# A change to a kernel

A Trainium2 kernel in raw Bass. Each change is traced through the code before it is run; then its result is given, and at the end why.

## The inputs

From the reference program:

~~~python
kernel_name = 'mk_decoder_preln_d2_seqx_r8_54b733'
~~~

The reference program's inputs, by name, type and shape:

~~~text
x: float32 [64, 64, 128]
ctx_1024: float32 [64, 64, 128]
mask_1x1xSxS2_bk0: bool [1, 1, 64, 64]
L0_attn_w_dw: float32 [128, 3]
L0_attn_w_pw: float32 [128, 128]
L0_attn_w_qkv: float32 [384, 128]
L0_attn_w_o: float32 [128, 128]
L0_attn_w_gate: float32 [128, 128]
L0_attn_b_gate: float32 [128]
L0_attn_ln_g: float32 [128]
L0_attn_ln_b: float32 [128]
L0_attn_w_moe_gate: float32 [4, 128]
L0_attn_w1: float32 [4, 512, 128]
L0_attn_b1: float32 [4, 512]
L0_attn_w2: float32 [4, 128, 512]
L0_attn_b2: float32 [4, 128]
L0_xattn_g1: float32 [128]
L0_xattn_b1: float32 [128]
L0_xattn_g2: float32 [128]
L0_xattn_b2: float32 [128]
L0_xattn_Wq: float32 [128, 1024]
L0_xattn_Wkv: float32 [128, 2048]
L0_xattn_Wout: float32 [1024, 128]
L0_ffn_router_w: float32 [8, 128]
L0_ffn_rg: float32 [8, 128, 512]
L0_ffn_ru: float32 [8, 128, 512]
L0_ffn_rd: float32 [8, 512, 128]
L0_ffn_sg: float32 [128, 1024]
L0_ffn_su: float32 [128, 1024]
L0_ffn_sd: float32 [1024, 128]
L1_attn_Wq: float32 [128, 128]
L1_attn_bq: float32 [128]
L1_attn_Wk: float32 [128, 128]
L1_attn_bk: float32 [128]
L1_attn_Wv: float32 [128, 128]
L1_attn_bv: float32 [128]
L1_attn_Wo: float32 [128, 128]
L1_attn_bo: float32 [128]
L1_xattn_Wq: float32 [128, 1024]
L1_xattn_Wk: float32 [128, 1024]
L1_xattn_Wv: float32 [128, 1024]
L1_xattn_Wo: float32 [1024, 128]
L1_xattn_rel_bias: float32 [16, 32]
L1_ffn_router_w: float32 [8, 128]
L1_ffn_router_b: float32 [8]
L1_ffn_expert_w: float32 [8, 128, 128]
L1_ffn_expert_b: float32 [8, 128]
~~~

## The kernel

This version passes the check below. Parts that the changes do not touch are left out, as marked.

~~~python
from contextlib import ExitStack
import concourse.bass as bass
from concourse import mybir
import numpy as np
F32 = mybir.dt.float32
U32 = mybir.dt.uint32
U8 = mybir.dt.uint8
ALU = mybir.AluOpType
ACT = mybir.ActivationFunctionType
AX = mybir.AxisListType
P = 128
D = 128
SEQ = 64
# ... lines 14 to 19 left out
N = GT * P
H = 16
HP = H // 2
DH0 = D // H
DHX = 64
# ... lines 25 to 45 left out
def over(ap, axis, count):
    shape = list(ap.shape)
    return ap.unsqueeze(axis).broadcast_to(shape[:axis] + [count] + shape[axis:])
# ... lines 49 to 57 left out
        self.stats = sem(name + "_stats")
        self.var = sem(name + "_var")
        self.rstd = sem(name + "_rstd")
        self.normed = sem(name + "_normed")
def step_of(g, d):
    return g, d
def count(step, per, extra):
    g, d = step
    return per * g + (per * d + extra)
def reach(engine, sem, value):
    if not isinstance(value, int) or value > 0:
        engine.wait_ge(sem, value)
def run_steps(engine, steps, body, depth=2, lead=1):
# ... lines 71 to 79 left out
def is_first(step):
    return isinstance(step[0], int) and step[1] == 0
def later(step, n):
    return step_of(step[0], step[1] + n)
def norm_stats(dve, m, step, src, sem, count_of_norms, before, tiles=2):
    total = tiles * count_of_norms
# ... lines 86 to 93 left out
def norm_root(pool, m, step, sem, count_of_norms, before, tiles=2):
    pool.wait_ge(sem.var, count(step, count_of_norms, before + 1))
    pool.tensor_tensor(m.rstd[:, 0:tiles], m.var_eps[:, 0:tiles], m.minus_half[:, 0:tiles], ALU.pow).then_inc(sem.rstd, 1)
def norm_apply(dve, m, step, src, dst, sem, count_of_norms, before, tiles=2):
# ... lines 98 to 104 left out
    l.NORMS = 3
    l.FOLDS = 4
    def sb(name, shape):
        return ctx.enter_context(nc.sbuf_tensor("xa_" + name, shape, F32))
    def sem(name):
        return stage_semaphore(nc, m, "xa_" + name)
    l.cn = sb("cn", [P, 2, D])
    l.xn = sb("xn", [P, 2, D])
    l.lat = sb("lat", [P, 2, D])
    l.kvT = sb("kvT", [P, 2, l.SB, 2 * SEQ])
    l.ln = NormSemaphores(sem, "ln")
# ... lines 116 to 142 left out
    NS = 2 * P
# ... lines 144 to 160 left out
        def sb(name, shape):
            return ctx.enter_context(nc.sbuf_tensor("la_" + name, shape, F32))
        def sem(name):
            return stage_semaphore(nc, m, "la_" + name)
        xn = sb("xn", [P, GT, D])
# ... lines 166 to 181 left out
        attnT = sb("attnT", [P, N])
# ... lines 183 to 187 left out
        top = sb("top", [P, GT])
# ... lines 189 to 197 left out
        ln = NormSemaphores(sem, "ln")
# ... lines 199 to 212 left out
        exp_ready = sem("exp_ready")
# ... lines 214 to 218 left out
        inverse_ready = sem("inverse_ready")
        kpar_ready = sem("kpar_ready")
        qpairs_ready = sem("qpairs_ready")
        scores_done = sem("scores_done")
        scores_ready = sem("scores_ready")
        num_done = sem("num_done")
        attn_ready = sem("attn_ready")
        gate_done = sem("gate_done")
        gate_ready = sem("gate_ready")
        out_done = sem("out_done")
# ... lines 229 to 684 left out
    STEPS = TILES // 2
    SB = 2 * P // SEQ
    NS = 2 * P
    KEYS = 2 * SEQ
    UNITS = 8
    UP = HP // 2
    PROJ = HP
    NORMS = 3
    LEAD = 2
    LAG = 2
    with ExitStack() as ctx:
        def sb(name, shape):
            return ctx.enter_context(nc.sbuf_tensor("xa_" + name, shape, F32))
        def sem(name):
            return stage_semaphore(nc, m, "xa_" + name)
        qk_fold, vo_fold = latent.qk_fold, latent.vo_fold
        cn, xn, lat, kvT = latent.cn, latent.xn, latent.lat, latent.kvT
# ... lines 702 to 704 left out
        qT = sb("qT", [P, 2, SB, H, SEQ])
        probs = sb("probs", [P, 4, UP, KEYS])
        probsT = sb("probsT", [P, 2, UP * P])
        top = sb("top", [P, 4, UP])
        total = sb("total", [P, 4, UP])
        attnT = sb("attnT", [P, 2, H, P])
        bank = m.bank
        TURN_BANK, ATTN_BANK, OUT_BANK, PROJ_BANK, IN_BANK = 2, 3, 4, 5, 7
        ln, kv_turned, kvT_ready = latent.ln, latent.kv_turned, latent.kvT_ready
# ... lines 714 to 716 left out
        proj_done = sem("proj_done")
        q_ready = sem("q_ready")
        scores_done = sem("scores_done")
        top_ready = sem("top_ready")
        less_top = sem("less_top")
        exp_ready = sem("exp_ready")
        sum_ready = sem("sum_ready")
        inverse_ready = sem("inverse_ready")
        probs_ready = sem("probs_ready")
        probs_turned = sem("probs_turned")
        probsT_ready = sem("probsT_ready")
        attn_done = sem("attn_done")
        attn_ready = sem("attn_ready")
        out_done = sem("out_done")
        x_added = sem("x_added")
# ... lines 732 to 736 left out
        def exists(step):
            return not isinstance(step[0], int) or step[0] + step[1] >= 0
        def unit(u):
            n = u % UNITS
            return n // 2, n % 2
# ... lines 742 to 774 left out
                def turn(step, u):
                    reach(pe, probs_ready, count(step, UNITS, u + 1))
                    reach(pe, probsT_ready, count(step, UNITS, u))
                    for n in range(UP):
                        mm = pe.transpose(bank(TURN_BANK)[:, P * n:P * n + P], probs[:, u % 4, n, :], w["ident"][:])
                    mm.then_inc(probs_turned, 1)
# ... lines 781 to 834 left out
                def copy(step, k, n):
                    act.wait_ge(proj_done, count(step, PROJ, n + 1))
                    act.activation(qT[:, k, :, 2 * n:2 * n + 2, :].rearrange("p s a q -> p a s q"),
                                   bank(PROJ_BANK + n % 2).rearrange("p (a s q) -> p a s q", a=2, q=SEQ), ACT.Copy)\
                        .then_inc(q_ready, 1)
# ... lines 840 to 964 left out
    UNITS = FS * GROUPS
# ... lines 966 to 969 left out
        def sb(name, shape, dtype=F32):
            return ctx.enter_context(nc.sbuf_tensor("rt_" + name, shape, dtype))
        def sem(name):
            return stage_semaphore(nc, m, "rt_" + name)
# ... lines 974 to 978 left out
        top = sb("top", [P, T])
        ranked = sb("ranked", [P, 2, T])
        pair_sum = sb("pair_sum", [P, T])
        first = sb("first", [P, T])
        equal = sb("equal", [P, E1, T])
        chosen = sb("chosen", [P, 2, E1, T])
        mask = sb("mask", [P, E1, T])
        summed = sb("summed", [P, E1, T])
# ... lines 987 to 994 left out
        bank = m.bank
# ... lines 996 to 999 left out
        ln = NormSemaphores(sem, "ln")
# ... lines 1001 to 1009 left out
        exp_ready = sem("exp_ready")
# ... lines 1011 to 1277 left out
def run_experts(nc, m):
    HALF = CAP // 2
    UNITS = 2 * FR
    PARTS = 3
    w = m.w
    with ExitStack() as ctx:
        def sb(name, shape):
            return ctx.enter_context(nc.sbuf_tensor("ex_" + name, shape, F32))
        def sem(name):
            return stage_semaphore(nc, m, "ex_" + name)
# ... lines 1288 to 1294 left out
        bank = m.bank
# ... lines 1296 to 1311 left out
        with nc.Block(no_gpsimd_drain=True) as block:
# ... lines 1313 to 1321 left out
            def _(pe):
# ... lines 1323 to 1335 left out
                def body(e, k, ahead):
# ... lines 1337 to 1339 left out
                    for n in range(UNITS):
                        half, f = n // FR, n % FR
# ... lines 1342 to 1398 left out
            def _(dve):
                def body(e, k, ahead):
                    if ahead < 0:
                        return
                    for n in range(UNITS):
                        half, f = n // FR, n % FR
# ... lines 1405 to 1408 left out
def slot_tiles(rows, e):
    return rows.rearrange("(e c p) d -> e p c d", c=CT, p=P)[bass.ds(e, 1)].rearrange("e p c d -> p (e c) d")
def biased_buffers(nc, m, ctx):
    b = Shared()
    INNER_TILES = 2
    def sb(name, shape, dtype=F32):
# ... lines 1415 to 1421 stand in the diff
    b.qT = [sb("qT_even", [P, H, P])]
    b.kT = [sb("kT_even", [P, H, P])]
    b.v = [sb("v_even", [P, INNER_TILES, INNER])]
    b.ln = NormSemaphores(sem, "ln")
    b.bias_ready = sem("bias_ready")
    b.in_turned = sem("in_turned")
    b.in_ready = sem("in_ready")
    b.proj_done = sem("proj_done")
    b.proj_even = sem("proj_even")
    b.proj_odd = sem("proj_odd")
    b.proj_banks = (6, 2)
    return b
def causal_attention(nc, m, biased):
    w = m.w
    STEPS = TILES // 2
    NS = 2 * P
    SB = NS // SEQ
    UNITS = 2
# ... lines 1440 to 1442 left out
    J = H // 4
# ... lines 1444 to 1447 left out
    with ExitStack() as ctx:
        def sb(name, shape):
            return ctx.enter_context(nc.sbuf_tensor("ca_" + name, shape, F32))
        def sem(name):
            return stage_semaphore(nc, m, "ca_" + name)
# ... lines 1453 to 1455 left out
        xn = sb("xn", [P, 2, D])
# ... lines 1457 to 1462 left out
        probs = sb("probs", [P, 2, 2 * HP, SEQ])
        probsT = sb("probsT", [P, 2, 2, J, P])
        top = sb("top", [P, 2, 2 * HP])
        rden = sb("rden", [P, NS])
        attnT = sb("attnT", [P, NS])
        mask_bits = ctx.enter_context(nc.sbuf_tensor("ca_mask_bits", [P, SEQ], U8))
        mask = sb("mask", [P, SEQ])
        hidden = sb("hidden", [P, SEQ])
        bank = m.bank
        TURN_BANK, ATTN_BANK, QK_BANK, ROW_BANK = 4, 5, 6, 7
        ln = NormSemaphores(sem, "ln")
# ... lines 1474 to 1490 left out
        scores_done = sem("scores_done")
        top_ready = sem("top_ready")
        less_top = sem("less_top")
        exp_ready = sem("exp_ready")
        probs_turned = sem("probs_turned")
        probsT_ready = sem("probsT_ready")
        attn_done = sem("attn_done")
        inverse_ready = sem("inverse_ready")
        attn_ready = sem("attn_ready")
        out_done = sem("out_done")
        x_added = sem("x_added")
        loaded_mask = sem("loaded_mask")
        bias_step = sem("bias_step")
# ... lines 1504 to 1521 left out
        with nc.Block() as block:
# ... lines 1523 to 1762 left out
                def exp(step, u):
                    act.wait_ge(less_top, count(step, UNITS, u + 1))
                    act.activation(probs[:, u], probs[:, u], ACT.Exp, scale=float(DH0) ** -0.5).then_inc(exp_ready, 1)
# ... lines 1766 to 1819 left out
            def _(pool):
# ... lines 1821 to 1847 left out
                for step in range(4, STEPS):
                    pool.wait_ge(ln.normed, 2 * step)
# ... lines 1850 to 1854 left out
            def _(dve):
# ... lines 1856 to 1861 left out
                def next_normed(first):
                    reach(dve, biased.in_turned, first)
                    norm_apply(dve, m, step_of(0, first), next_tile(first), lambda t: biased.xn[:, t, :], biased.ln, 1, 0, NEXT_NORMS)
                def copy_next_q(n):
                    dve.wait_ge(biased.proj_done, n + 1)
                    dve.tensor_copy(next_q(n), next_q_bank(n)).then_inc(biased.proj_odd, 1 if n < 2 else 5)
                def scale_mask():
                    dve.wait_ge(loaded_mask, 32)
# ... lines 1870 to 1881 stand in the diff
                    norm_stats(dve, m, step, row(step), ln, 1, 0)
                def normed(step):
                    reach(dve, hT_turned, count(step, 1, 0))
                    norm_apply(dve, m, step, row(step), lambda t: xn[:, t, :], ln, 1, 0)
                def softmax(step, u):
                    def by_quarter(ap):
                        return ap.rearrange("p (g n) k -> p g n k", g=QUARTERS)
                    scores = m.ps[:, 0:QUARTERS, 0:NS].rearrange("p g (n k) -> p g n k", k=SEQ)
                    dve.wait_ge(scores_done, count(step, UNITS, u + 1))
                    dve.tensor_reduce(top[:, u].rearrange("p (g n) -> p g n", g=QUARTERS), scores, AX.X, ALU.max).then_inc(top_ready, 1)
                    reach(dve, probs_turned, count(step, 2 * UNITS, 2 * u - 2))
                    dve.wait_ge(top_ready, count(step, UNITS, u + 1))
                    dve.tensor_tensor(by_quarter(probs[:, u]), scores, by_quarter(over(top[:, u], 2, SEQ)), ALU.subtract)\
                        .then_inc(less_top, 1)
                def normalise(step, k):
                    dve.wait_ge(attn_done, count(step, UNITS, UNITS))
                    dve.reciprocal(rden[:], bank(ATTN_BANK)[:, NS:]).then_inc(inverse_ready, 1)
                    dve.wait_ge(inverse_ready, count(step, 1, 1))
                    dve.tensor_tensor(attnT[:], bank(ATTN_BANK)[:, 0:NS], rden[:], ALU.mult).then_inc(attn_ready, 1)
                def add(step):
                    dve.wait_ge(out_done, count(step, 1, 1))
                    out = m.X[:, bass.ds(count(step, 2, 0), 2), :]
                    dve.tensor_tensor(out, bank(ROW_BANK)[:, 0:NS].rearrange("p (t n) -> p t n", n=P), out, ALU.add)\
                        .then_inc(x_added, 1)
                def body(step, k, ahead):
                    here, before = ahead >= 0, has(step, 1)
# ... lines 1908 to 1944 left out
                for first in range(2):
                    stats(step_of(0, first))
                    normed(step_of(0, first))
                run_steps(dve, STEPS, body, DEPTH, LEAD)
                dve.wait_ge(x_added, STEPS)
def biased_attention(nc, m, b, route):
    w = m.w
    STEPS = TILES // 2
    NS = 2 * P
# ... lines 1954 to 1961 stand in the diff
    with ExitStack() as ctx:
        def sb(name, shape, dtype=F32):
# ... lines 1964 to 1970 stand in the diff
        kT = b.kT + [sb("kT_odd", [P, H, P])]
        v = b.v + [sb("v_odd", [P, 2, INNER])]
        probs = sb("probs", [P, 4, UH, 2, SEQ])
        probsT = sb("probsT", [P, 2, UH, P])
        top = sb("top", [P, 4, 2 * UH])
        total = sb("total", [P, 4, 2 * UH])
        attnT = sb("attnT", [P, 2, HP, P])
        bank = m.bank
        TURN_BANK, ATTN_BANK, OUT_BANK = 7, 3, 5
        ln, bias_ready, in_turned, in_ready = b.ln, b.bias_ready, b.in_turned, b.in_ready
# ... lines 1981 to 1987 stand in the diff
        exp_ready = sem("exp_ready")
        sum_ready = sem("sum_ready")
        inverse_ready = sem("inverse_ready")
        probs_ready = sem("probs_ready")
        probs_turned = sem("probs_turned")
        probsT_ready = sem("probsT_ready")
        attn_done = sem("attn_done")
        attn_ready = sem("attn_ready")
        out_done = sem("out_done")
        x_added = sem("x_added")
        top_turned = sem("top_turned")
        topT_ready = sem("topT_ready")
        topT_kept = sem("topT_kept")
# ... lines 2001 to 2022 stand in the diff
                pe.wait_ge(m.loaded_biased, 32)
                pe.wait_ge(m.loaded_top, 16)
                def turn_inputs(step):
                    pe.wait_ge(ln.normed, count(step, NORMS, NORMS))
                    pe.wait_ge(rows_ready, count(step, 1, -1))
                    copied(pe, step, -2)
                    for n, src in enumerate((xn, rows)):
                        for t in range(2):
# ... lines 2031 to 2086 stand in the diff
                        mm = pe.matmul(bank(OUT_BANK)[:, P * t:P * t + P], attnT[:, t, hp, :], w["bo1"][:, hp, :],
                                       start=(hp == 0), stop=(hp == HP - 1))
                    mm.then_inc(out_done, 1)
                def turn_top(top):
                    without_inputs = max(top[0] + top[1] + LAG + 2 - STEPS, 0)
                    pe.wait_ge(ln.normed, count(top, NORMS, NORMS * (LAG + 3) - 2) - 2 * without_inputs)
                    reach(pe, top_logits_ready, count(top, 1, 0))
                    for t in range(2):
                        mm = pe.transpose(bank(OUT_BANK)[:, NS + P * t:NS + P * t + P], xn[:, 2 + t, :], w["ident"][:])
                    mm.then_inc(top_turned, 1)
                def top_logits(top):
                    pe.wait_ge(topT_ready, count(top, 1, 1))
                    for t in range(2):
                        mm = pe.matmul(bank(OUT_BANK)[:, NS + E1 * t:NS + E1 * t + E1],
                                       topT[:, t, :], w["router1"][:], start=True, stop=True)
# ... lines 2102 to 2136 stand in the diff
            def _(act):
                def inputs(step):
# ... lines 2139 to 2186 stand in the diff
                pool.wait_ge(m.loaded_ctx, 16)
                def input_rows(step):
                    reach(pool, in_turned, count(step, 1, 0))
                    pool.tensor_copy(rows[:], m.C[:, bass.ds(count(step, 2, 0), 2), :]).then_inc(rows_ready, 1)
                def keep_top(top):
                    pool.wait_ge(topT_ready, count(top, 1, 1))
# ... lines 2193 to 2230 stand in the diff
                        if isinstance(step[0], int):
                            src = step_of(0, min(max(src[0] + src[1], 0), STEPS - 1))
                        return m.X[:, bass.ds(count(src, 2, t % 2), 1), :]
                    return tile
                def stats(step):
                    top = later(step, -2 - LAG)
                    if exists(top):
                        dve.wait_ge(x_added, count(top, 1, 1))
                    norm_stats(dve, m, step, row(step), ln, 1, 0, NORMS)
                def normed(step, tiles):
# ... lines 2241 to 2326 stand in the diff
    w = m.w
    r = Shared()
    PARTS = (slice(0, TILES - GT), slice(TILES - GT, TILES))
    def sb(name, shape):
        return ctx.enter_context(nc.sbuf_tensor("te_" + name, shape, F32))
    prob = sb("prob", [P, TILES, E1])
    top = sb("top", [P, TILES])
    total = sb("total", [P, TILES])
    first = sb("first", [P, TILES])
# ... lines 2336 to 2338 left out
    r.exp_ready = stage_semaphore(nc, m, "te_exp_ready")
    r.ROUTED = 10
    def less_top(dve, part):
        at, done = PARTS[part], r.ROUTED * part
        dve.tensor_reduce(top[:, at], m.top_logits[:, at], AX.X, ALU.max).then_inc(r.routed, 1)
        dve.wait_ge(r.routed, done + 1)
        dve.tensor_tensor(prob[:, at], m.top_logits[:, at], over(top[:, at], 2, E1), ALU.subtract).then_inc(r.routed, 1)
    def exponentials(act, part):
        at = PARTS[part]
        act.wait_ge(r.routed, r.ROUTED * part + 2)
        act.activation(prob[:, at], prob[:, at], ACT.Exp).then_inc(r.exp_ready, 1)
    def choose(dve, part):
        at, done = PARTS[part], r.ROUTED * part
# ... lines 2352 to 2369 left out
    r.less_top, r.exponentials, r.choose = less_top, exponentials, choose
    return r
def top_expert(nc, m, route):
# ... lines 2373 to 2377 left out
    with ExitStack() as ctx:
        def sb(name, shape, dtype=F32):
            return ctx.enter_context(nc.sbuf_tensor("te_" + name, shape, dtype))
        def sem(name):
            return stage_semaphore(nc, m, "te_" + name)
# ... lines 2383 to 2385 left out
        summed = sb("summed", [P, 2, D])
        parts = sb("parts", [P, 2, E1, D])
        bank = m.bank
        BIAS_BANK = 6
        ln = NormSemaphores(sem, "ln")
# ... lines 2391 to 2576 left out
def decoder(nc, dram, out):
    with ExitStack() as ctx:
# ... lines 2579 to 2581 left out
        def sb(name, shape, dtype=F32):
            return ctx.enter_context(nc.sbuf_tensor(name, shape, dtype))
        def sem(name):
            return ctx.enter_context(nc.semaphore(name))
        m.X = sb("X", [P, TILES, D])
        m.C = sb("C", [P, TILES, D])
        m.ps = ctx.enter_context(nc.psum_tensor("ps", [P, 8, 512], F32))
        m.bank = lambda n: m.ps[:, n, :]
# ... lines 2590 to 2595 left out
        m.bias_values = sb("bias_values", [P, SEQ * HP])
# ... lines 2597 to 2599 left out
        m.top_logits = sb("top_logits", [P, TILES, E1])
# ... lines 2601 to 2668 left out
        route = top_route(nc, m, ctx)
# ... lines 2670 to 2782 left out
~~~

## The check

Each version is built for the chip and then run in the instruction-level simulator with its race detector on. The run must end, and the outputs must be finite and agree with the reference within bounds. A version can fail by a data race, a semaphore race, a deadlock, NaN or inf, wrong values, a read of memory that it has not written, or a refusal by the build. The simulator fills memory that was never written with NaN and refuses most reads of bytes that still belong to an earlier tile.

## Change 1, to the kernel above

~~~diff
--- before.py
+++ after.py
@@ -1415,7 +1415,6 @@
         return ctx.enter_context(nc.sbuf_tensor("ba_" + name, shape, dtype))
     def sem(name):
         return stage_semaphore(nc, m, "ba_" + name)
-    b.scaled_mask = sb("scaled_mask", [P, SEQ])
     b.bias = sb("bias", [P, HP, SEQ])
     b.xn = sb("xn", [P, 4, D])
     b.inT = sb("inT", [P, 2, 2 * P])
@@ -1870,12 +1869,11 @@
                     dve.tensor_copy(mask[:], mask_bits[:]).then_inc(bias_step, 1)
                     dve.wait_ge(bias_step, 1)
                     dve.tensor_scalar(hidden[:], mask[:], 1.0, -LOWEST, ALU.subtract, ALU.mult).then_inc(bias_step, 1)
-                    dve.tensor_scalar(biased.scaled_mask[:], mask[:], DHX ** -0.5, None, ALU.mult).then_inc(bias_step, 1)
                 def mask_bias():
                     dve.wait_ge(bias_loaded, 32)
-                    dve.tensor_tensor(biased.bias[:], m.bias_values[:].rearrange("p (h k) -> p h k", h=HP), over(mask[:], 1, HP),
-                                      ALU.mult).then_inc(bias_step, 1)
-                    dve.wait_ge(bias_step, 4)
+                    dve.scalar_tensor_tensor(out=biased.bias[:], in0=m.bias_values[:].rearrange("p (h k) -> p h k", h=HP),
+                                             scalar=DHX ** 0.5, in1=over(mask[:], 1, HP), op0=ALU.mult, op1=ALU.mult).then_inc(bias_step, 1)
+                    dve.wait_ge(bias_step, 3)
                     dve.tensor_tensor(biased.bias[:], biased.bias[:], over(hidden[:], 1, HP), ALU.add).then_inc(biased.bias_ready, 1)
                 def stats(step):
                     dve.wait_ge(combined, count(step, ADDS, ADDS))
@@ -1954,8 +1952,8 @@
     UNITS = 4
     UH = HP // 2
     PROJ = 12
+    HEADS_PROJ = 8
     COPIES = PROJ // 2
-    PER_SLOT = PROJ // UNITS
     NORMS = 4
     LEAD = 3
     LAG = 2
@@ -1964,7 +1962,7 @@
             return ctx.enter_context(nc.sbuf_tensor("ba_" + name, shape, dtype))
         def sem(name):
             return stage_semaphore(nc, m, "ba_" + name)
-        scaled_mask, bias, xn, inT = b.scaled_mask, b.bias, b.xn, b.inT
+        bias, xn, inT = b.bias, b.xn, b.inT
         topT = sb("topT", [P, 2, P])
         rows = sb("rows", [P, 2, D])
         qT = b.qT + [sb("qT_odd", [P, H, P])]
@@ -1981,7 +1979,6 @@
         proj_done, proj_even, proj_odd = b.proj_done, b.proj_even, b.proj_odd
         rows_ready = sem("rows_ready")
         scores_done = sem("scores_done")
-        masked = sem("masked")
         biased = sem("biased")
         top_ready = sem("top_ready")
         less_top = sem("less_top")
@@ -2001,22 +1998,18 @@
         keep_begun = sem("keep_begun")
         top_logits_done = sem("top_logits_done")
         top_logits_ready = sem("top_logits_ready")
-        def unit(u):
-            return u % UNITS // 2, u % 2
         def copied(engine, step, n):
             reach(engine, (proj_even, proj_odd)[n % 2], count(step, COPIES, n // 2 + 1))
         def projected(k, n):
-            if n < 8:
+            if n < HEADS_PROJ:
                 return (qT, kT)[n // 4][k][:, 4 * (n % 4):4 * (n % 4) + 4, :].rearrange("p h n -> p (h n)")
-            return v[k][:, (n - 8) // 2, N * (n % 2):N * (n % 2 + 1)]
+            return v[k][:, (n - HEADS_PROJ) // 2, N * (n % 2):N * (n % 2 + 1)]
         def proj_bank(n):
             return bank(b.proj_banks[n % 2])
         def exists(step):
             return not isinstance(step[0], int) or step[0] + step[1] >= 0
         def by_head(u):
             return probs[:, u % 4].rearrange("p h b k -> p (h b) k")
-        def softmax_late(step, ahead, s):
-            return not (s == 0 and is_first(step)) and (ahead >= 1 or ahead == 0 and s == 0)
         with nc.Block() as block:
             @block.tensor
             def _(pe):
@@ -2031,56 +2024,59 @@
                             mm = pe.transpose(proj_bank(0)[:, NS * n + P * t:NS * n + P * t + P], src[:, t, :],
                                               w["ident"][:])
                     mm.then_inc(in_turned, 1)
-                def projection(step, n):
+                def project_heads(step, n):
                     if n == 0:
                         pe.wait_ge(in_ready, count(step, 1, 1))
                     copied(pe, step, n - 2)
-                    if n < 8:
-                        tokens = inT[:, n // 4, :].rearrange("p (t b q) -> p b t q", t=2, b=2)
-                        for h in range(4):
-                            at = DHX * (4 * (n % 4) + h)
+                    tokens = inT[:, n // 4, :].rearrange("p (t b q) -> p b t q", t=2, b=2)
+                    for h in range(4):
+                        at = DHX * (4 * (n % 4) + h)
+                        for seq in range(2):
+                            mm = pe.matmul(proj_bank(n)[SEQ * seq:SEQ * seq + SEQ, P * h:P * h + P],
+                                           (w["bq"], w["bk"])[n // 4][:, at:at + DHX], tokens[:, seq], start=True, stop=True)
+                    mm.then_inc(proj_done, 1)
+                def project_values(step, n):
+                    copied(pe, step, n - 2)
+                    t = (n - HEADS_PROJ) // 2
+                    pe.matmul(proj_bank(n), inT[:, 1, P * t:P * t + P], w["bv1"][:, N * (n % 2):N * (n % 2 + 1)],
+                              start=True, stop=True).then_inc(proj_done, 1)
+                def score(step, k, t):
+                    copied(pe, step, HEADS_PROJ - 2)
+                    copied(pe, step, HEADS_PROJ - 1)
+                    reach(pe, biased, count(step, UNITS, 2 * t))
+                    at = slice(SEQ * t, SEQ * t + SEQ)
+                    for half in range(2):
+                        for n in range(UH * half, UH * half + UH):
                             for seq in range(2):
-                                mm = pe.matmul(proj_bank(n)[SEQ * seq:SEQ * seq + SEQ, P * h:P * h + P],
-                                               (w["bq"], w["bk"])[n // 4][:, at:at + DHX], tokens[:, seq], start=True, stop=True)
-                    else:
-                        t = (n - 8) // 2
-                        mm = pe.matmul(proj_bank(n), inT[:, 1, P * t:P * t + P], w["bv1"][:, N * (n % 2):N * (n % 2 + 1)],
-                                       start=True, stop=True)
-                    mm.then_inc(proj_done, 1)
-                def score(k, u):
-                    t, half = unit(u)
-                    at = slice(SEQ * t, SEQ * t + SEQ)
-                    for n in range(UH):
-                        for seq in range(2):
-                            part = slice(SEQ * seq, SEQ * seq + SEQ)
-                            for par in range(2):
-                                head = 2 * (UH * half + n) + par
-                                mm = pe.matmul(bank(seq)[SEQ * par:SEQ * par + SEQ, SEQ * n:SEQ * n + SEQ],
-                                               qT[k][part, head, at], kT[k][part, head, at], start=True, stop=True)
-                    mm.then_inc(scores_done, 1)
-                def turn(step, u):
-                    reach(pe, probs_ready, count(step, UNITS, u + 1))
-                    reach(pe, probsT_ready, count(step, UNITS, u))
-                    for n in range(UH):
-                        mm = pe.transpose(bank(TURN_BANK)[:, P * n:P * n + P],
-                                          probs[:, u % 4, n].rearrange("p b k -> p (b k)"), w["ident"][:])
-                    mm.then_inc(probs_turned, 1)
-                def attend(k, u):
-                    t, half = unit(u)
-                    for n in range(UH):
+                                part = slice(SEQ * seq, SEQ * seq + SEQ)
+                                for par in range(2):
+                                    mm = pe.matmul(bank(seq)[SEQ * par:SEQ * par + SEQ, SEQ * n:SEQ * n + SEQ],
+                                                   qT[k][part, 2 * n + par, at], kT[k][part, 2 * n + par, at],
+                                                   start=True, stop=True)
+                        mm.then_inc(scores_done, 1)
+                def attend(step, k, t):
+                    copied(pe, step, PROJ - 2)
+                    copied(pe, step, PROJ - 1)
+                    pe.wait_ge(probsT_ready, count(step, UNITS, 2 * t + 2))
+                    reach(pe, attn_ready, count(step, 2, t))
+                    for n in range(HP):
                         for par in range(2):
-                            head = 2 * (UH * half + n) + par
+                            head = 2 * n + par
                             for seq in range(2):
                                 part = slice(SEQ * seq, SEQ * seq + SEQ)
                                 mm = pe.matmul(bank(ATTN_BANK + seq)[DHX * par:DHX * par + DHX, SEQ * n:SEQ * n + SEQ],
                                                v[k][part, t, DHX * head:DHX * head + DHX],
-                                               probsT[part, u % 2, n, SEQ * par:SEQ * par + SEQ], start=True, stop=True)
+                                               probsT[part, n // UH, n % UH, SEQ * par:SEQ * par + SEQ], start=True, stop=True)
                     mm.then_inc(attn_done, 1)
-                def attendable(step, u):
-                    pe.wait_ge(probsT_ready, count(step, UNITS, u + 1))
-                    reach(pe, attn_ready, count(step, UNITS, u))
+                def turn(step, u):
+                    pe.wait_ge(probs_ready, count(step, UNITS, u + 1))
+                    reach(pe, probsT_ready, count(step, UNITS, u))
+                    for n in range(UH):
+                        mm = pe.transpose(bank(TURN_BANK)[:, P * n:P * n + P],
+                                          probs[:, u, n].rearrange("p b k -> p (b k)"), w["ident"][:])
+                    mm.then_inc(probs_turned, 1)
                 def project(step, t):
-                    pe.wait_ge(attn_ready, count(step, UNITS, 2 * t + 2))
+                    pe.wait_ge(attn_ready, count(step, 2, t + 1))
                     if t == 0:
                         reach(pe, x_added, count(step, 1, 0))
                     for hp in range(HP):
@@ -2102,35 +2098,40 @@
                     mm.then_inc(top_logits_done, 1)
                 def body(step, k, ahead):
                     here, before = ahead >= 0, not is_first(step)
-                    top = later(step, -LAG)
-                    for s in range(UNITS):
-                        if s == 3 and exists(top):
-                            turn_top(top)
-                        if ahead >= 1:
-                            for n in range(PER_SLOT):
-                                projection(later(step, 1), PER_SLOT * s + n)
-                        if s == 0 and ahead == 0:
-                            copied(pe, step, PROJ - 2)
-                            copied(pe, step, PROJ - 1)
-                        if ahead == 0:
-                            reach(pe, masked, count(step, UNITS, s))
-                            score(k, s)
-                        if before and s % 2:
-                            if s == 3 and exists(top):
-                                pe.wait_ge(topT_ready, count(top, 1, 1))
-                            project(later(step, -1), s // 2)
-                        if s == 3 and exists(top):
-                            top_logits(top)
-                        if here and s >= 2 or before and s < 2:
-                            turn(step, s - 2)
-                        if s == UNITS - 1 and ahead >= 2:
-                            turn_inputs(later(step, 2))
-                        if ahead >= 1:
-                            reach(pe, masked, count(step, UNITS, s))
-                            score(k, s)
-                        if here and s >= 3 or before and s < 3:
-                            attendable(step, s - 3)
-                            attend(k if s >= 3 else 1 - k, s - 3)
+                    top, last, coming = later(step, -LAG), later(step, -1), later(step, 1)
+                    if here:
+                        score(step, k, 0)
+                    if before:
+                        attend(last, 1 - k, 0)
+                    if ahead >= 1:
+                        for n in range(HEADS_PROJ):
+                            project_heads(coming, n)
+                    if before:
+                        turn(last, 2)
+                        project(last, 0)
+                        turn(last, 3)
+                    if here:
+                        score(step, k, 1)
+                    if before:
+                        attend(last, 1 - k, 1)
+                    if here:
+                        turn(step, 0)
+                    if ahead >= 1:
+                        project_values(coming, HEADS_PROJ)
+                        project_values(coming, HEADS_PROJ + 1)
+                    if here:
+                        turn(step, 1)
+                    if exists(top):
+                        turn_top(top)
+                    if before:
+                        project(last, 1)
+                    if ahead >= 1:
+                        project_values(coming, HEADS_PROJ + 2)
+                        project_values(coming, HEADS_PROJ + 3)
+                    if exists(top):
+                        top_logits(top)
+                    if ahead >= 2:
+                        turn_inputs(later(step, 2))
                 for n in range(STEPS + 1):
                     body(step_of(0, n), n % 2, min(2, STEPS - 1 - n))
             @block.scalar
@@ -2139,48 +2140,62 @@
                     act.wait_ge(in_turned, count(step, 1, 1))
                     act.activation(inT[:].rearrange("p a n -> p (a n)"), proj_bank(0), ACT.Copy).then_inc(in_ready, 1)
                 def copy(step, k, n):
-                    if n % 2 == 0:
-                        act.wait_ge(proj_done, count(step, PROJ, n + 1))
-                        act.activation(projected(k, n), proj_bank(n), ACT.Copy).then_inc(proj_even, 1)
+                    act.wait_ge(proj_done, count(step, PROJ, n + 1))
+                    act.activation(projected(k, n), proj_bank(n), ACT.Copy).then_inc(proj_even, 1)
                 def exp(step, u):
                     act.wait_ge(less_top, count(step, UNITS, u + 1))
-                    act.activation(probs[:, u % 4], probs[:, u % 4], ACT.Exp).then_inc(exp_ready, 1)
+                    act.activation(probs[:, u], probs[:, u], ACT.Exp, scale=DHX ** -0.5).then_inc(exp_ready, 1)
+                def copy_turned(step, u):
+                    act.wait_ge(probs_turned, count(step, UNITS, u + 1))
+                    reach(act, attn_done, count(step, 2, u // 2))
+                    act.activation(probsT[:, u % 2].rearrange("p a n -> p (a n)"), bank(TURN_BANK), ACT.Copy)\
+                        .then_inc(probsT_ready, 1)
+                def copy_attended(step, t):
+                    act.wait_ge(attn_done, count(step, 2, t + 1))
+                    reach(act, out_done, count(step, 2, t - 1))
+                    act.activation(attnT[:, t].rearrange("p h (b q) -> p b h q", q=SEQ),
+                                   m.ps[:, ATTN_BANK:ATTN_BANK + 2, :].rearrange("p b (h q) -> p b h q", q=SEQ),
+                                   ACT.Copy).then_inc(attn_ready, 1)
                 def top_rows(top):
                     act.wait_ge(top_turned, count(top, 1, 1))
                     reach(act, topT_kept, count(top, 1, 0))
                     act.activation(topT[:], tiles_of(bank(OUT_BANK)[:, NS:]), ACT.Copy).then_inc(topT_ready, 1)
                 def body(step, k, ahead):
                     here, before = ahead >= 0, not is_first(step)
-                    top = later(step, -LAG)
-                    for s in range(UNITS):
-                        if s == 3 and exists(top):
-                            top_rows(top)
-                        if ahead >= 1:
-                            for n in range(PER_SLOT):
-                                copy(later(step, 1), 1 - k, PER_SLOT * s + n)
-                        if softmax_late(step, ahead, s):
-                            exp(step, s - 1)
-                        if s == 2 and ahead < 0:
-                            route.exponentials(act, 0)
-                        if here and s >= 2 or before and s < 2:
-                            u = s - 2
-                            act.wait_ge(probs_turned, count(step, UNITS, u + 1))
-                            reach(act, attn_done, count(step, UNITS, u - 1))
-                            act.activation(probsT[:, u % 2].rearrange("p a n -> p (a n)"), bank(TURN_BANK), ACT.Copy)\
-                                .then_inc(probsT_ready, 1)
-                        if s == UNITS - 1 and ahead >= 2:
-                            inputs(later(step, 2))
-                        if here and s >= 3 or before and s < 3:
-                            u = s - 3
-                            t, half = unit(u)
-                            act.wait_ge(attn_done, count(step, UNITS, u + 1))
-                            if half == 0:
-                                reach(act, out_done, count(later(step, 0 if u >= 0 else -1), 2, t - 1))
-                            act.activation(attnT[:, t, UH * half:UH * half + UH, :].rearrange("p h (b q) -> p b h q", q=SEQ),
-                                           m.ps[:, ATTN_BANK:ATTN_BANK + 2, 0:UH * SEQ].rearrange("p b (h q) -> p b h q", q=SEQ),
-                                           ACT.Copy).then_inc(attn_ready, 1)
-                        if ahead == 0:
-                            exp(step, s)
+                    top, last, coming = later(step, -LAG), later(step, -1), later(step, 1)
+                    if before:
+                        copy_attended(last, 0)
+                    if ahead >= 1:
+                        copy(coming, 1 - k, 0)
+                    if here:
+                        exp(step, 0)
+                    if ahead >= 1:
+                        copy(coming, 1 - k, 2)
+                    if here:
+                        exp(step, 1)
+                    if ahead >= 1:
+                        copy(coming, 1 - k, 4)
+                        copy(coming, 1 - k, 6)
+                    if before:
+                        copy_turned(last, 2)
+                        copy_turned(last, 3)
+                        copy_attended(last, 1)
+                    if ahead < 0:
+                        route.exponentials(act, 0)
+                    if here:
+                        copy_turned(step, 0)
+                        exp(step, 2)
+                    if ahead >= 1:
+                        copy(coming, 1 - k, 8)
+                    if here:
+                        exp(step, 3)
+                        copy_turned(step, 1)
+                    if exists(top):
+                        top_rows(top)
+                    if ahead >= 1:
+                        copy(coming, 1 - k, 10)
+                    if ahead >= 2:
+                        inputs(later(step, 2))
                 run_steps(act, STEPS, body, lead=LEAD)
             @block.gpsimd
             def _(pool):
@@ -2193,38 +2208,34 @@
                     reach(pool, keep_begun, count(top, 1, 0))
                     pool.tensor_tensor(m.pool_spare[:, 0, :], m.minus_half[:], m.minus_half[:], ALU.add).then_inc(keep_begun, 1)
                     pool.tensor_copy(m.turned_rows[:, bass.ds(count(top, 2, 0), 2), :], topT[:]).then_inc(topT_kept, 1)
-                def add_bias(step, u):
-                    part = bias[:, UH * (u % 2):UH * (u % 2) + UH, :]
-                    pool.wait_ge(masked, count(step, UNITS, u + 1))
-                    pool.tensor_tensor(probs[:, u % 4], probs[:, u % 4], over(part, 2, 2), ALU.add).then_inc(biased, 1)
+                def less(step, u):
+                    pool.wait_ge(top_ready, count(step, UNITS, u + 1))
+                    pool.tensor_tensor(by_head(u), by_head(u), over(top[:, u], 2, SEQ), ALU.subtract).then_inc(less_top, 1)
+                def normalise(step, u):
+                    pool.wait_ge(inverse_ready, count(step, UNITS, u + 1))
+                    pool.tensor_tensor(by_head(u), by_head(u), over(total[:, u], 2, SEQ), ALU.mult).then_inc(probs_ready, 1)
                 def body(step, k, ahead):
-                    if ahead < 0:
+                    if ahead < 0 or exists(later(step, -LAG - 1)):
                         keep_top(later(step, -LAG - 1))
-                    for s in range(UNITS if ahead >= 0 else 1):
-                        if s == 0 and ahead >= 0 and exists(later(step, -LAG - 1)):
-                            keep_top(later(step, -LAG - 1))
-                        first = ahead == 0 or s % 2 == 0
-                        if s == 1 and ahead >= 1 or s == 0 and ahead < 0:
-                            norm_root(pool, m, later(step, 2), ln, 1, 0, NORMS)
-                        if ahead >= 0 and first:
-                            add_bias(step, s)
-                        if s >= 1 or not is_first(step):
-                            u = s - 1
-                            pool.wait_ge(inverse_ready, count(step, UNITS, u + 1))
-                            pool.tensor_tensor(by_head(u), by_head(u), over(total[:, u % 4], 2, SEQ), ALU.mult)\
-                                .then_inc(probs_ready, 1)
-                        if ahead >= 0 and not first:
-                            add_bias(step, s)
-                        if s == 1 and ahead == 0:
-                            norm_root(pool, m, later(step, 2), ln, 1, 0, NORMS)
-                        if s == 1 and ahead >= 2:
-                            input_rows(later(step, 2))
-                pool.wait_ge(bias_ready, 1)
+                    if ahead >= 0:
+                        less(step, 0)
+                        less(step, 1)
+                        normalise(step, 0)
+                        normalise(step, 1)
+                    norm_root(pool, m, later(step, 2), ln, 1, 0, NORMS)
+                    if ahead >= 2:
+                        input_rows(later(step, 2))
+                    if ahead >= 0:
+                        less(step, 2)
+                        less(step, 3)
+                        normalise(step, 2)
+                        normalise(step, 3)
                 run_steps(pool, STEPS, body, lead=LEAD)
                 keep_top(step_of(0, STEPS - 2))
             @block.vector
             def _(dve):
                 dve.wait_ge(m.loaded_top, 16)
+                dve.wait_ge(bias_ready, 1)
                 def row(step):
                     def tile(t):
                         src = later(step, -2 - LAG) if t >= 2 else step
@@ -2241,86 +2252,78 @@
                     top = later(step, -2 - LAG)
                     dve.wait_ge(ln.rstd, count(step, 1, 1))
                     if 0 in tiles:
-                        if isinstance(step[0], int) and step[0] + step[1] >= STEPS:
-                            return
                         reach(dve, in_turned, count(step, 1, 0))
                     if 2 in tiles and exists(top):
                         reach(dve, top_turned, count(top, 1, 0))
                     for t in tiles:
                         dve.tensor_scalar(xn[:, t, :], row(step)(t), m.mean_var[:, t, 0:1], m.rstd[:, t:t + 1],
                                           ALU.subtract, ALU.mult).then_inc(ln.normed, 1)
-                def mask_scores(step, u):
+                def bias_and_top(step, u):
+                    half = u % 2
                     dve.wait_ge(scores_done, count(step, UNITS, u + 1))
                     reach(dve, probs_turned, count(step, UNITS, u - 3))
-                    dve.tensor_tensor(probs[:, u % 4].rearrange("p n b k -> p b n k"),
-                                      m.ps[:, 0:2, 0:UH * SEQ].rearrange("p b (n k) -> p b n k", k=SEQ),
-                                      over(over(scaled_mask[:], 1, UH), 1, 2), ALU.mult).then_inc(masked, 1)
+                    dve.tensor_tensor(probs[:, u].rearrange("p n b k -> p b n k"),
+                                      m.ps[:, 0:2, UH * SEQ * half:UH * SEQ * (half + 1)].rearrange("p b (n k) -> p b n k", k=SEQ),
+                                      over(bias[:, UH * half:UH * half + UH, :], 1, 2), ALU.add).then_inc(biased, 1)
+                    dve.wait_ge(biased, count(step, UNITS, u + 1))
+                    dve.tensor_reduce(top[:, u], by_head(u), AX.X, ALU.max).then_inc(top_ready, 1)
                 def top_scores(top):
                     dve.wait_ge(top_logits_done, count(top, 1, 1))
                     dve.tensor_tensor(m.top_logits[:, bass.ds(count(top, 2, 0), 2), :],
                                       bank(OUT_BANK)[:, NS:NS + 2 * E1].rearrange("p (t e) -> p t e", e=E1),
                                       over(w["router_b"][:], 1, 2), ALU.add).then_inc(top_logits_ready, 1)
                 def copy(step, k, n):
-                    if n % 2:
-                        dve.wait_ge(proj_done, count(step, PROJ, n + 1))
-                        dve.tensor_copy(projected(k, n), proj_bank(n)).then_inc(proj_odd, 1)
+                    dve.wait_ge(proj_done, count(step, PROJ, n + 1))
+                    dve.tensor_copy(projected(k, n), proj_bank(n)).then_inc(proj_odd, 1)
                 def summed(step, u):
                     dve.wait_ge(exp_ready, count(step, UNITS, u + 1))
-                    dve.tensor_reduce(total[:, u % 4], by_head(u), AX.X, ALU.add).then_inc(sum_ready, 1)
+                    dve.tensor_reduce(total[:, u], by_head(u), AX.X, ALU.add).then_inc(sum_ready, 1)
                     dve.wait_ge(sum_ready, count(step, UNITS, u + 1))
-                    dve.reciprocal(total[:, u % 4], total[:, u % 4]).then_inc(inverse_ready, 1)
-                def less(step, u):
-                    dve.wait_ge(biased, count(step, UNITS, u + 1))
-                    dve.tensor_reduce(top[:, u % 4], by_head(u), AX.X, ALU.max).then_inc(top_ready, 1)
-                    dve.wait_ge(top_ready, count(step, UNITS, u + 1))
-                    dve.tensor_tensor(by_head(u), by_head(u), over(top[:, u % 4], 2, SEQ), ALU.subtract).then_inc(less_top, 1)
+                    dve.reciprocal(total[:, u], total[:, u]).then_inc(inverse_ready, 1)
+                def add(step):
+                    dve.wait_ge(out_done, count(step, 2, 2))
+                    out = m.X[:, bass.ds(count(step, 2, 0), 2), :]
+                    dve.tensor_tensor(out, bank(OUT_BANK)[:, 0:NS].rearrange("p (t n) -> p t n", n=P), out, ALU.add)\
+                        .then_inc(x_added, 1)
                 def body(step, k, ahead):
                     here, before = ahead >= 0, not is_first(step)
-                    for s in range(UNITS):
-                        if s == 2 and ahead >= 0:
-                            normed(later(step, 2), (2, 3))
-                        if ahead >= 1:
-                            copy(later(step, 1), 1 - k, PER_SLOT * s)
-                        if s == 3 and ahead >= 1:
-                            summed(step, 1)
-                            copy(later(step, 1), 1 - k, PER_SLOT * s + 1)
-                        if s == 2 and ahead >= 1:
-                            copy(later(step, 1), 1 - k, PER_SLOT * s + 1)
-                        if softmax_late(step, ahead, s):
-                            less(step, s - 1)
-                        if s < 2 and ahead >= 1:
-                            copy(later(step, 1), 1 - k, PER_SLOT * s + 1)
-                        if ahead >= 1:
-                            copy(later(step, 1), 1 - k, PER_SLOT * s + 2)
-                        if s == 1 and ahead >= 1:
-                            stats(later(step, 2))
-                        if s == 3 and ahead >= 1:
-                            normed(later(step, 2), (0, 1))
-                            summed(step, 2)
-                        if ahead == 0 or s % 2 == 0 and ahead >= 1:
-                            mask_scores(step, s)
-                        if ahead == 0 and s or s == 0 and before:
-                            summed(step, s - 1)
-                        if ahead >= 1 and s == 1:
-                            summed(step, 0)
-                        if s % 2 and ahead >= 1:
-                            mask_scores(step, s)
-                        if s == 0 and ahead < 0 or s == 1 and ahead == 0:
-                            stats(later(step, 2))
-                        if s == 1 and ahead < 0:
-                            normed(later(step, 2), (2, 3))
-                        if ahead == 0:
-                            less(step, s)
-                        if s == 1 and ahead < 0:
-                            route.less_top(dve, 0)
-                            route.choose(dve, 0)
-                        if s == 3 and exists(later(step, -LAG)):
-                            top_scores(later(step, -LAG))
-                        if s == 3 and before:
-                            dve.wait_ge(out_done, count(step, 2, 0))
-                            out = m.X[:, bass.ds(count(step, 2, -2), 2), :]
-                            dve.tensor_tensor(out, bank(OUT_BANK)[:, 0:NS].rearrange("p (t n) -> p t n", n=P), out, ALU.add)\
-                                .then_inc(x_added, 1)
+                    top, last, coming = later(step, -LAG), later(step, -1), later(step, 1)
+                    if here:
+                        bias_and_top(step, 0)
+                        bias_and_top(step, 1)
+                    if ahead >= 1:
+                        copy(coming, 1 - k, 1)
+                    if here:
+                        summed(step, 0)
+                    if ahead >= 1:
+                        copy(coming, 1 - k, 3)
+                    if here:
+                        summed(step, 1)
+                    if ahead >= 1:
+                        copy(coming, 1 - k, 5)
+                    stats(later(step, 2))
+                    if ahead >= 1:
+                        copy(coming, 1 - k, 7)
+                    if here:
+                        bias_and_top(step, 2)
+                        bias_and_top(step, 3)
+                    normed(later(step, 2), (2, 3))
+                    if ahead < 0:
+                        route.less_top(dve, 0)
+                        route.choose(dve, 0)
+                    if ahead >= 1:
+                        copy(coming, 1 - k, 9)
+                    if here:
+                        summed(step, 2)
+                        summed(step, 3)
+                    if ahead >= 2:
+                        normed(later(step, 2), (0, 1))
+                    if before:
+                        add(last)
+                    if ahead >= 1:
+                        copy(coming, 1 - k, 11)
+                    if exists(top):
+                        top_scores(top)
                 run_steps(dve, STEPS, body, lead=LEAD)
                 dve.wait_ge(top_logits_ready, STEPS - 1)
 def top_route(nc, m, ctx):
~~~

### Trace

1. The diff in order.
   - `biased_buffers` loses `scaled_mask`.
   - `scale_mask` loses one op and one `bias_step` increment. `mask_bias` becomes `scalar_tensor_tensor` with scalar `DHX ** 0.5`, and its wait becomes 3.
   - `HEADS_PROJ` replaces the literal 8. `PER_SLOT`, semaphore `masked`, `unit` and `softmax_late` go.
   - PE: projections split in two; `score` and `attend` handle a whole tile t (banks 0, 1 and 3, 4, all 512 columns); `attn_ready` counts 2 per step; the body is reordered.
   - ACT: only even copies, `exp` with `scale=DHX ** -0.5`, `copy_turned`, `copy_attended`.
   - Pool: `less` and `normalise`; `add_bias` and the `bias_ready` wait go.
   - DVE: a `bias_ready` wait, `bias_and_top`, `add`, and a new order around `top_scores`.

2. Do the mask counts still fit? The tensor copy makes `bias_step` 1, `hidden` makes it 2 and the new product 3. `dve.wait_ge(bias_step, 3)` needs all three, so the add reads finished data. The new op has two SBUF inputs and an immediate, all starting at partition 0. This closes.

3. Is the arithmetic kept? The old form was score·mask/8 + (bias·mask + hidden). The new form is score + 8·bias·mask + hidden, with the 1/8 applied inside `exp` after the maximum is subtracted. Visible keys agree. Masked keys keep their score beside `hidden`, whose size follows from `LOWEST`; the `LOWEST` line is not printed, but the name and its use make it dominant. No fault shows.

4. Do PE and the copies wait for each other for ever? Take a middle step s.
   - `score(s, k, 0)` needs `biased` 4s, met by the previous body.
   - `attend(last, 1 - k, 0)` needs `probsT_ready` 4(s-1)+2, from `copy_turned(last, 1)` in the previous ACT body.
   - Heads n = 0..7 need copies n-2. ACT interleaves 0, exp 0, 2, exp 1, 4, 6, and those exps need Pool `less` 0 and 1, which need `top_ready` from DVE's first two calls.
   - `turn(last, 2)` needs `normalise(last, 2)`, already queued in the last Pool body; `turn(last, 3)` needs `copy_turned(last, 2)`, after ACT copy 6.
   - `score(s, k, 1)` needs `biased` 4s+2. Values 8 to 11 need copies 6 to 9; copy 8 follows exp 2, which needs `less` 2, after `norm_root`, after `stats`.
   No cycle appears. At the ends, s = 0 skips every `last` call and s = STEPS runs only the `last` and `top` calls.

5. Does `ln.normed` still match `turn_top`? With 8 increments from the two early steps, after the (2, 3) call of step s the count is 8+4s+2 = 4s+10. `turn_top` waits 4(s-2)+18 = 4s+10. At s = STEPS-1 the (0, 1) call of STEPS-2 was skipped, and `without_inputs` = 1 takes off 2; at STEPS it takes off 4. This matches.

6. Are SBUF slots reused safely? `probs[:, u]` is rewritten after `probs_turned` 4s+u-3, which is `turn(last, u)`. `probsT[:, 0]` for u = 2 waits `attn_done` 2s+1, which is `attend` of t = 0. `attnT[:, t]` waits `out_done` 2s+t-1, the projection of the same t one step earlier. `v[1 - k]` is copied after `project_values`, issued behind `attend(last, 1 - k, 1)`, and the Trainium skill's TensorE page has matmuls complete in program order. All closed.

7. PSUM banks 0 and 1. `score` loops halves: half 0 writes columns 0:256 of both banks, then `mm.then_inc(scores_done, 1)`, then half 1 writes columns 256:512 of the same banks. DVE waits `scores_done` 4s+1 for u = 0 and reads `m.ps[:, 0:2, 0:256]`. Does any wait hold the half 1 matmuls until that read ends? The only waits are at the top of `score`: `reach(pe, biased, count(step, UNITS, 2 * t))`, 0 for s = 0, t = 0. Nothing sits between the halves. At s = 0 DVE reads banks 0 and 1 once the value is 1 while PE issues 16 more matmuls into those banks, on the same partitions. The addresses are disjoint. The Trainium skill's PSUM page says disjoint columns of one bank and quadrant still collide between two engines, and that PSUM must be guarded by bank. The old code had `reach(pe, masked, count(step, UNITS, s))` before each half unit, which held this pair apart.

8. OUT_BANK 5, ACT against PE. `turn_top` writes columns 256:512 and `top_rows` reads them on ACT. The old body had `pe.wait_ge(topT_ready, count(top, 1, 1))` before the projection of t = 1; the new one goes from `turn_top(top)` to `project(last, 1)`. That waits `attn_ready` 2(s-1)+2, set by `copy_attended(last, 1)`, which ACT issues well before `top_rows`. PE may therefore write columns 128:256 of bank 5 while ACT reads 256:512. The removed wait protected no bytes of that projection, only the bank.

9. OUT_BANK, DVE against PE. `add(last)` waits `out_done` 2s and reads columns 0:256, while `top_logits` writes from column 256 right behind the projections. The old DVE order ran `top_scores`, which waits `top_logits_done`, before the add. The new order puts `add` first, so this pair is also unordered.

10. Other banks: attention banks 3 and 4 are guarded by `attn_ready` 2s+t against `copy_attended`, projection banks 6 and 2 by `copied` (and bank 6 after `turn_inputs` by `in_ready`), TURN_BANK by `probsT_ready`. All hold whole-bank order.

11. Weighing: counts, slots and queue order hold, so a deadlock or a stale SBUF read is not expected. Three same-bank pairs lost their order; the first, in step 7, is met at step 0 on every run. The forecast is a PSUM bank conflict between the half 1 score matmuls and the DVE bias read. What remains uncertain is how strictly disjoint columns are checked, since the bytes themselves never overlap.

Verdict before the run: it fails with a data race (chance of passing: 25 in 100).

### Result

The version failed with a data race.

~~~text
PsumBankConflict: PSUM bank conflict (core 0): DVE READ(ps) and the earlier PE WRITE(ps) both use PSUM bank 0, partitions 0-31, and nothing orders them: the earlier instruction is PE instruction #7020 and engine DVE is only synchronized with PE instructions through #7007.
Prior Instruction I-10531 :  PE Matmult out=[dt.float32@ps_set+448:[[4096, 64], [1, 64]]] in=[dt.float32@ba_kT_even_set+1792:[[2048, 64], [1, 64]], dt.float32@ba_qT_even_set+1792:[[2048, 64], [1, 64]]] start_tensor_calc=True stop_tensor_calc=True tile_size=(64, 64) tile_position=(0, 0) 
Current Instruction I-15542 : DVE TensorTensor wait:S[ba_scores_done]>=1 out=[dt.float32@ba_probs_set:[[2048, 128], [64, 2], [128, 4], [1, 64]]] in=[dt.float32@ps_set:[[4096, 128], [512, 2], [1, 256]], dt.float32@ba_bias_set:[[512, 128], [0, 2], [1, 256]]] op=AluOpType.add  update:S[ba_biased]++1
~~~

## Trying a fix

Steps 7, 8 and 9 found this. PE #7020 is a half 1 matmul, starting at `ps_set+448` of bank 0; the DVE add waits only `ba_scores_done` >= 1, which reaches #7007. Step 9's swap also lets `top_scores` escape `x_added`, which guards the next `project(last, 0)`.

~~~diff
--- before.py
+++ after.py
@@ -2125,4 +2125,6 @@
                         turn_top(top)
                     if before:
+                        if exists(top):
+                            pe.wait_ge(topT_ready, count(top, 1, 1))
                         project(last, 1)
                     if ahead >= 1:
@@ -2261,5 +2263,5 @@
                 def bias_and_top(step, u):
                     half = u % 2
-                    dve.wait_ge(scores_done, count(step, UNITS, u + 1))
+                    dve.wait_ge(scores_done, count(step, UNITS, u - half + 2))
                     reach(dve, probs_turned, count(step, UNITS, u - 3))
                     dve.tensor_tensor(probs[:, u].rearrange("p n b k -> p b n k"),
@@ -2319,10 +2321,10 @@
                     if ahead >= 2:
                         normed(later(step, 2), (0, 1))
+                    if exists(top):
+                        top_scores(top)
                     if before:
                         add(last)
                     if ahead >= 1:
                         copy(coming, 1 - k, 11)
-                    if exists(top):
-                        top_scores(top)
                 run_steps(dve, STEPS, body, lead=LEAD)
                 dve.wait_ge(top_logits_ready, STEPS - 1)
~~~

DVE now reads banks 0 and 1 after both halves, and the next `score` already waits for both reads. In `OUT_BANK`, `top_rows` precedes `project(last, 1)`, and `top_scores` precedes `add(last)`, so `x_added` again covers both reads. The new risk is deadlock: `top_rows` needs only earlier PE work, and `top_logits` needs copies 8 and 9, not 11. No cycle appears. A hidden fault in left-out lines remains possible, but a pass is likely. Chance of passing: 84 in 100.

The patched version passed the check.

The run confirms that the three hunks together pass; none was tested alone, and the patched version was not run on a chip. The patch cures the fault, giving up the overlap of the u = 0 and u = 2 bias reads with the half 1 matmuls. A second `reach` on `biased` between the halves would be another place. "Steps 7, 8 and 9 found this" is too wide: the message names step 7's pair. "`top_rows` needs only earlier PE work" is false: it also waits for `topT_kept`, which Pool raises.

## Why change 1 failed

The deciding rule is in the message and in the Trainium skill's PSUM page: two engines in one bank and quadrant need ordering, disjoint columns included. Before the change, `reach(pe, masked, count(step, UNITS, s))` stood before each half's scores. That page measured TensorE write against VectorE read raising `PSUM_COLLISION` with wrong read data, so a chip would be harmed if the accesses overlap in time.

The trace in hindsight. The forecast was right. Step 7 decided it: the pair and step 0 match the message, which names bank 0 alone, and #7020 is the 13th of the 16 later matmuls.

Step 7 is false in "The only waits are at the top of `score`: `reach(pe, biased". Two `copied` waits stand there too; none lies between the halves. Step 4 is false in "s = STEPS runs only the `last` and `top` calls": that holds for PE, but DVE still runs `stats(later(step, 2))` and Pool `norm_root`.

Step 11's "Three same-bank pairs lost their order" is two short. With `add` before `top_scores`, the `x_added` wait in `project(last, 0)` no longer covers the previous body's `top_scores` read of OUT_BANK. In the last two bodies, which run no `project_heads`, no other wait orders that pair. The other missed pair is two reads of OUT_BANK, `top_rows` on ACT and `add(last)` on DVE: the removed `topT_ready` wait before `project(last, 1)` had ordered them, and the PSUM page counts reads against reads. The patch restores that wait.

Step 3 rests on the unprinted `LOWEST`, step 5 on left-out early increments.

The result settles step 11's doubt: disjoint columns count. The pairs of steps 8 and 9 are likely faults, but no run reported them. The patched version has neither: it waits `topT_ready` before `project(last, 1)` and runs `top_scores` before `add`.

To carry over. When a producer's PSUM work is merged or reordered, check at each semaphore increment whether the same engine still writes that bank and quadrant afterwards while the released reader works, even in other columns. Check also whether two engines' reads of one bank and quadrant have lost their order. A wait moved past a matmul into a shared bank needs the same check.
